# A change to a kernel

A Trainium2 kernel in raw Bass. Each change is traced through the code before it is run; then its result is given, and at the end why.

## The inputs

From the reference program:

~~~python
kernel_name = 'mk_xattn_seq_d1_seqx_r2_9a43aa'
~~~

The reference program's inputs, by name, type and shape:

~~~text
x: float32 [8, 512, 1024]
ctx_2048: float32 [8, 512, 1024]
mask_Bx1xSxS2_ff0: float32 [8, 1, 512, 512]
L0_xattn_Wq: float32 [1024, 1024]
L0_xattn_bq: float32 [1024]
L0_xattn_Wk: float32 [1024, 256]
L0_xattn_bk: float32 [256]
L0_xattn_Wv: float32 [1024, 256]
L0_xattn_bv: float32 [256]
L0_xattn_Wo: float32 [1024, 1024]
L0_xattn_bo: float32 [1024]
L0_xattn_gamma: float32 [1024]
L0_xattn_beta: float32 [1024]
~~~

## The kernel

This version passes the check below. Parts that the changes do not touch are left out, as marked.

~~~python
from contextlib import ExitStack
import concourse.bass as bass
from concourse import mybir
F32 = mybir.dt.float32
F32R = mybir.dt.float32r
ALU = mybir.AluOpType
ACT = mybir.ActivationFunctionType
P = 128
# ... lines 9 to 14 stand in the diff
        at.append((pos, len(at), entry))
    more = not (last and g == 7)
    mixed = 32 - HEAD - TAIL
    inner = 16 - HEAD - TAIL
    p2_at = list(range(HEAD)) + [HEAD + (mixed * (n + 1)) // (inner + 1) - 1 for n in range(inner)] + \
        list(range(32 - TAIL, 32))
    p1_at = [pos for pos in range(32) if pos not in p2_at]
    for i, x in enumerate(p2_at):
        put(x, "p2", i)
    if more:
        put(-0.5, "load_stack")
# ... lines 26 to 33 stand in the diff
    put(p2_at[7] + 0.1, "sums_out_before")
    for st in range(3):
        put(p2_at[4 * st + 5] + 0.1, "pv", st)
    if g == 0:
        for j in range(2):
# ... lines 39 to 46 stand in the diff
            put(14.6 + 4 * st, "mask_turn", st)
# ... lines 48 to 55 stand in the diff
            x = first + gap * d
            put(x, "x_turn", src, d)
            if d + 2 < 8:
# ... lines 59 to 110 stand in the diff
    KV = wk.shape[1]
    HD = 32
    NG = KV // HD
    GH = D // KV
    KD = D // P
    LT, ST = L // P, S // P
    SCALE = float(HD) ** -0.5
    EPS = 1e-6
    NB = B
    assert (L, S, GH * HD, NG, KD) == (512, 512, P, 8, 8)
# ... lines 121 to 158 stand in the diff
        def sem(name):
            return stack.enter_context(nc.semaphore(name))
        def dram(name, shape, dt):
            return nc.dram_tensor(name, shape, dt, kind="Internal").ap()
        q_hi_d = dram("q_hi_d", [NB * NG, P, L], F32)
        q_lo_d = dram("q_lo_d", [NB * NG, P, L], F32)
        k_hi_d = dram("k_hi_d", [NB * 2, P, S], F32)
        k_lo_d = dram("k_lo_d", [NB * 2, P, S], F32)
        o_d = dram("o_d", [NB * NG, P, L], F32)
        r_d = dram("r_d", [NB * NG, GH, L], F32)
        ri_d = dram("ri_d", [NB * NG, GH, L], F32)
        w_hi = sb("w_hi", [P, KD, D + 2 * KV], F32R)
        w_lo = sb("w_lo", [P, KD, D + 2 * KV], F32R)
        xT_hi = sb("xT_hi", [P, KD, L], F32R)
        xT_lo = sb("xT_lo", [P, KD, L], F32R)
        x_raw = sb("x_raw", [P, 2, L], F32)
        ident = sb("ident", [P, P], F32)
        ones = sb("ones", [P, HD], F32)
        bq_c = sb("bq_c", [P, NG], F32)
        bq_s = sb("bq_s", [P, NG], F32)
        bkv_c = sb("bkv_c", [P, 4], F32)
        eps_c = sb("eps_c", [P, 1], F32)
        row_max = sb("row_max", [P, 4 * GH], F32)
        shift = sb("shift", [P, 2 * 4 * GH], F32R)
        shift_rows = sb("shift_rows", [2 * 4 * GH, P], F32R)
        vT_sb = sb("vT_sb", [P, 2, S], F32)
# ... lines 185 to 187 left out
        with ExitStack() as first_part:
            def sb1(name, shape, dt):
                return sb(name, shape, dt, first_part)
            mask_l = sb1("mask_l", [P, LT, S], F32)
            mask_s = sb1("mask_s", [P, ST, L], F32)
            probs = sb1("probs", [P, 8, L], F32)
            q_stack = [sb1(f"q_stack{i}", [98, GH, L], F32R) for i in range(2)]
            k_stack = [sb1(f"k_stack{i}", [98, S], F32R) for i in range(2)]
            v_sb = sb1("v_sb", [P, ST, KV], F32)
            part = sb1("part", [P, L], F32)
# ... lines 198 to 205 left out
        bo_b = sb("bo_b", [P, D], F32)
        gamma_b = sb("gamma_b", [P, D], F32)
        beta_b = sb("beta_b", [P, D], F32)
        stats = sb("stats", [P, 2, 6], F32)
        mean_var = sb("mean_var", [P, 2], F32)
# ... lines 211 to 217 stand in the diff
        bias_scaled = sem("bias_scaled")
        w_in = [sem(f"w_in{i}") for i in range(8)]
        w_hi_done, w_lo_done = sem("w_hi_done"), sem("w_lo_done")
# ... lines 221 to 226 stand in the diff
        mask_in = sem("mask_in")
        stack_in = sem("stack_in")
        p1_done, max_done = sem("p1_done"), sem("max_done")
        neg_hi, neg_lo = sem("neg_hi"), sem("neg_lo")
        shift_in = sem("shift_in")
        p2_done, masked, exp_done = sem("p2_done"), sem("masked"), sem("exp_done")
        pv_done = sem("pv_done")
        acc_done, sum_done = sem("acc_done"), sem("sum_done")
        o_out, r_out, out_stored = sem("o_out"), sem("r_out"), sem("out_stored")
        wo_in = [sem("wo_in0"), sem("wo_in1")]
        wo_hi_done, wo_lo_done = sem("wo_hi_done"), sem("wo_lo_done")
        r_in, r_done, ri_stored = sem("r_in"), sem("r_done"), sem("ri_stored")
        rows_in = sem("rows_in")
        o_in = [sem(f"o_in{i}") for i in range(4)]
        normed, on_hi, on_lo = sem("normed"), sem("on_hi"), sem("on_lo")
        res_in = [sem("res_in0"), sem("res_in1")]
        res_bo = sem("res_bo")
        y_full, y_added = sem("y_full"), sem("y_added")
        y_stat, y_mv, y_std, y_rstd, y_cen = (sem(n) for n in ("y_stat", "y_mv", "y_std", "y_rstd", "y_cen"))
        z_done = sem("z_done")
        z_stored = [sem("z_stored0"), sem("z_stored1")]
# ... lines 248 to 252 left out
        def wait(eng, s, value):
            if not (isinstance(value, int) and value <= 0):
                eng.wait_ge(s, value)
# ... lines 256 to 259 left out
        def walk(eng, do):
# ... lines 261 to 265 left out
            with eng.Fori(1, NB - 1) as t:
                for g in range(NG):
                    for e in STEPS[g]:
                        do(t, g, e)
            for g in range(NG):
                for e in LAST[g]:
                    do(NB - 1, g, e)
        def group(t, g):
            return NG * t + g
        def first(t, g):
# ... lines 276 to 295 stand in the diff
            cut = NG * (NB - 1)
            r = (a[0:cut] if part == 0 else a[cut:NG * NB]).rearrange("g h l -> (g h l)")
            return r.rearrange("(p f) -> p f", p=P)
        def halves(odd):
            if odd:
                return w_hi[:, :, D:D + 512], w_lo[:, :, D:D + 512]
            return xT_hi[:, :, :], xT_lo[:, :, :]
        block = stack.enter_context(nc.Block())
        @block.sync
        def _(sp):
            def w_piece(n):
                if n < 16:
# ... lines 308 to 330 stand in the diff
                elif kind == "load_mask":
                    wait(sp, max_done, 128 * (t + 1))
                    sp.dma_start(mask_l[:, :, :], mask[t + 1, 0].rearrange("(a p) s -> p a s", p=P))\
                      .then_inc(mask_in, 16)
                elif kind == "split" and e[1] not in (2, 3) and not made_before(t, e):
                    m, nt = e[1], t - e[2]
                    sp.wait_ge(part_lo_done, split_no(nt, m))
                    hi_dst, lo_dst = (k_hi_d, k_lo_d) if m < 2 else (q_hi_d, q_lo_d)
                    row = 2 * (nt + 1) + m if m < 2 else NG * (nt + 1) + m - 4
                    sp.dma_start(hi_dst[row], part_hi[:, :].bitcast(F32)).then_inc(qk_stored, 16)
                    sp.dma_start(lo_dst[row], part[:, :]).then_inc(qk_stored, 16)
                elif kind == "load_stack":
                    G = group(t, g) + 1
                    b = (g + 1) % 2
                    nt, ng = (t, g + 1) if g + 1 < NG else (t + 1, 0)
                    counts = 16 * (G - 1), 32 * split_no(nt - 1, 4 + ng)
                    counted_ahead(sp, *counts)
                    wait(sp, p2_done, counts[0])
                    wait(sp, qk_stored, counts[1])
                    q_hi, q_lo = (a[G].rearrange("(h d) l -> d h l", h=GH) for a in (q_hi_d, q_lo_d))
                    kr = 2 * nt + ng // 4
                    k0 = HD * (ng % 4)
                    k_hi, k_lo = (a[kr][k0:k0 + HD, :] for a in (k_hi_d, k_lo_d))
                    for i, (q, k) in enumerate(((q_hi, k_hi), (q_lo, k_hi), (q_hi, k_lo))):
                        sp.dma_start(k_stack[b][HD * i:HD * (i + 1), :].bitcast(F32), k).then_inc(stack_in, 16)
                        sp.dma_start(q_stack[b][HD * i:HD * (i + 1), :, :].bitcast(F32), q).then_inc(stack_in, 16)
# ... lines 357 to 363 stand in the diff
                elif kind == "out_before" and not first(t, g):
                    store_o(group(t, g) - 1)
                elif kind == "sums_out_before" and not first(t, g):
                    store_r(group(t, g) - 1)
                elif kind == "wo_hi_lo":
# ... lines 369 to 371 left out
                    sp.dma_start(x_raw[:, n % 2, :], wo[(n // 2) * P:(n // 2 + 1) * P,
                                                        (n % 2) * 512:(n % 2 + 1) * 512]).then_inc(wo_in[n % 2], 16)
                elif kind == "recip":
                    sp.wait_ge(out_stored, 32 * NG * (NB - 1))
# ... lines 376 to 378 left out
            def store_o(G):
                sp.wait_ge(o_out, G + 1)
                sp.dma_start(o_d[G], out_sb[:, :]).then_inc(out_stored, 16)
            def store_r(G):
                sp.wait_ge(r_out, G + 1)
                sp.dma_start(r_d[G], out_sb[0:P:HD, :]).then_inc(out_stored, 16)
# ... lines 385 to 387 left out
            sp.wait_ge(out_stored, 32 * NG * NB)
# ... lines 389 to 392 left out
            def load_o(b, g):
                n = NG * b + g
                wait(sp, on_lo, n - 3)
# ... lines 396 to 399 left out
            def load_res(b, lt):
                T = LT * b + lt
                wait(sp, y_added, 2 * (T - 1))
# ... lines 403 to 436 left out
            sp.wait_ge(z_stored[0], 16 * 2 * NB)
            sp.wait_ge(z_stored[1], 16 * 2 * NB)
        @block.gpsimd
        def _(pool):
            nc.gpsimd.memset(ident[:, :], 0.0).then_inc(consts_ready, 1)
            nc.gpsimd.memset(ones[:, :], 1.0).then_inc(consts_ready, 1)
            nc.gpsimd.memset(eps_c[:, :], EPS).then_inc(consts_ready, 1)
            for i in range(2):
                pool.wait_ge(consts_ready, 3 + i)
                nc.gpsimd.memset(k_stack[i][96:98, :].bitcast(F32), 1.0).then_inc(consts_ready, 1)
# ... lines 447 to 449 left out
            def do(t, g, e):
                kind = e[0]
                if kind == "split" and e[1] not in (2, 3) and not made_before(t, e):
                    pool.wait_ge(part_hi_done, split_no(t - e[2], e[1]))
                    nc.gpsimd.tensor_tensor(part[:, :], part[:, :], part_hi[:, :].bitcast(F32), ALU.subtract)\
                      .then_inc(part_lo_done, 1)
                elif kind == "p2" and e[1] >= 4:
                    i = e[1]
                    G = group(t, g)
                    st, h = i // 4, i % 4
                    if st == 1 and h == 0:
                        wait(pool, sum_done, G)
                    if st >= 2:
                        pool.wait_ge(acc_done, 12 * G + 4 * (st - 2) + h + 1)
                    pool.wait_ge(exp_done, 16 * G + i + 1)
                    nc.gpsimd.tensor_tensor(acc[:, h, :], probs[:, h, :] if st == 1 else acc[:, h, :],
                                            probs[:, 4 * (st % 2) + h, :], ALU.add).then_inc(acc_done, 1)
                elif kind == "wo_hi_lo":
                    n = e[1]
                    pool.wait_ge(wo_hi_done, n + 1)
                    k, c = n // 2, (n % 2) * 512
                    nc.gpsimd.tensor_tensor(w_lo[:, k, c:c + 512], x_raw[:, n % 2, :],
                                            w_hi[:, k, c:c + 512].bitcast(F32), ALU.subtract).then_inc(wo_lo_done, 1)
            walk(pool, do)
            def lo(b, g, odd):
                n = NG * b + g
                _, d_lo = halves(odd)
                d_hi, _ = halves(odd)
                pool.wait_ge(on_hi, n + 1)
                nc.gpsimd.tensor_tensor(d_lo[:, g, :], o_raw[:, g % 4, :], d_hi[:, g, :].bitcast(F32),
                                        ALU.subtract).then_inc(on_lo, 1)
# ... lines 481 to 488 left out
            def batch_rows(b, odd, more):
                for lt in range(LT):
# ... lines 491 to 493 left out
                        lo(b + 1, 2 * lt + 1, 1 - odd)
            with pool.Fori(0, NB // 2 - 1) as p:
                batch_rows(2 * p, 0, True)
                batch_rows(2 * p + 1, 1, True)
            batch_rows(NB - 2, 0, True)
# ... lines 499 to 552 stand in the diff
                    act.wait_ge(masked, n + 1)
# ... lines 554 to 560 stand in the diff
                    out_r(group(t, g) - 1)
                elif kind == "wo_hi_lo":
# ... lines 563 to 569 stand in the diff
                wait(act, out_stored, 32 * G)
                nc.scalar.activation(out_sb[:, :], O_ps[:, :], ACT.Copy).then_inc(o_out, 1)
            def out_r(G):
                act.wait_ge(sum_done, G + 1)
                act.wait_ge(out_stored, 32 * G + 16)
                nc.scalar.activation(out_sb[:, :], R_ps[:, :], ACT.Copy).then_inc(r_out, 1)
            walk(act, do)
            out_o(NB * NG - 1)
            out_r(NB * NG - 1)
            def hi(b, g, odd):
                n = NG * b + g
                d_hi, _ = halves(odd)
                act.wait_ge(normed, n + 1)
                wait(act, y_full, 8 * (b - 1) if not (isinstance(b, int) and b == 0) else 0)
                nc.scalar.activation(d_hi[:, g, :], o_raw[:, g % 4, :], ACT.Copy).then_inc(on_hi, 1)
            def root(b, lt):
                T = LT * b + lt
                act.wait_ge(y_mv, T + 1)
                nc.scalar.activation(std[:, :], mean_var[:, 1:2], ACT.Sqrt, bias=eps_c[:, :]).then_inc(y_std, 1)
# ... lines 589 to 597 left out
            batch_rows(1, 1, True)
            with act.Fori(1, NB // 2 - 1) as p:
                batch_rows(2 * p, 0, True)
                batch_rows(2 * p + 1, 1, True)
            batch_rows(NB - 2, 0, True)
# ... lines 603 to 621 stand in the diff
                    h, lt = i // 4, i % 4
                    if i == 0:
                        dve.wait_ge(mask_in, 16 * (t + 2) if g == 7 else 16 * (t + 1))
# ... lines 625 to 631 stand in the diff
                    G = group(t, g) + 1
# ... lines 633 to 639 stand in the diff
                                                   in1=shift[:, 0:16].bitcast(F32), op0=ALU.mult, op1=ALU.subtract)\
                      .then_inc(neg_lo, 1)
                elif kind == "p2":
                    i = e[1]
# ... lines 644 to 652 stand in the diff
                    nc.vector.reciprocal(sums[:, 0:EARLY], sums[:, 0:EARLY]).then_inc(r_done, 1)
            walk(dve, do)
            dve.wait_ge(r_in, 32)
            nc.vector.reciprocal(sums[:, EARLY:], sums[:, EARLY:]).then_inc(r_done, 1)
            def norm(b, g):
# ... lines 658 to 663 left out
            def rows(b, lt):
# ... lines 665 to 667 left out
                for c in range(2):
                    dve.wait_ge(y_full, 2 * T + c + 1)
                    nc.vector.tensor_tensor(y_sb[:, i, c * 512:(c + 1) * 512], Y[2 * i + c][:, :],
                                            x_res[:, i, c * 512:(c + 1) * 512], ALU.add).then_inc(y_added, 1)
# ... lines 672 to 678 left out
                wait(dve, z_stored[i], 16 * (2 * b + lt // 2))
                nc.vector.scalar_tensor_tensor(out=z_sb[:, i, :], in0=y_sb[:, i, :], scalar=mean_var[:, 0:1],
                                               in1=gamma_b[:, :], op0=ALU.subtract, op1=ALU.mult).then_inc(y_cen, 1)
# ... lines 682 to 685 left out
                nc.vector.scalar_tensor_tensor(out=z_sb[:, i, :], in0=z_sb[:, i, :], scalar=rstd[:, :],
                                               in1=beta_b[:, :], op0=ALU.mult, op1=ALU.add).then_inc(z_done, 1)
# ... lines 688 to 694 left out
            with dve.Fori(1, NB - 1) as b:
                batch_rows(b, True)
            batch_rows(NB - 1, False)
        @block.tensor
        def _(pe):
            pe.wait_ge(consts_ready, 6)
            def do(t, g, e):
# ... lines 702 to 807 stand in the diff
                pe.wait_ge(on_lo, NG * (b + 1))
                for lt in range(LT):
                    T = LT * b + lt
                    i = lt % 2
                    for c in range(2):
                        if isinstance(b, int) and b == 0 and lt < 2:
                            pe.wait_ge(exp_done, 16 * NG * NB)
                            pe.wait_ge(max_done, 16 * NG * NB)
                        else:
                            pe.wait_ge(y_added, 2 * (T - 2) + c + 1)
                        for k in range(KD):
                            for n, (o, w) in enumerate(((d_hi, w_lo), (d_lo, w_hi), (d_hi, w_hi))):
                                mm = nc.tensor.matmul(Y[2 * i + c][:, :], o[:, k, lt * P:(lt + 1) * P],
                                                      w[:, k, c * 512:(c + 1) * 512],
                                                      start=(k == 0 and n == 0), stop=(k == KD - 1 and n == 2))
                        mm.then_inc(y_full, 1)
# ... lines 824 to 830 left out
def kernel(**inputs):
# ... lines 832 to 837 left out
    for name in _INS:
        a = _np.ascontiguousarray(inputs[name])
        arrays[f"in_{name}_dram"] = a
        args.append(nc.dram_tensor(f"in_{name}_dram", a.shape, _mybir.dt.from_np(a.dtype), kind="ExternalInput").ap())
    shape = inputs["x"].shape
    args.append(nc.dram_tensor("out_0_dram", shape, _mybir.dt.float32, kind="ExternalOutput").ap())
# ... lines 844 to 846 left out
~~~

## The check

Each version is built for the chip and then run in the instruction-level simulator with its race detector on. The run must end, and the outputs must be finite and agree with the reference within bounds. A version can fail by a data race, a semaphore race, a deadlock, NaN or inf, wrong values, a read of memory that it has not written, or a refusal by the build. The simulator fills memory that was never written with NaN and refuses most reads of bytes that still belong to an earlier tile.

## Change 1, to the kernel above

~~~diff
--- before.py
+++ after.py
@@ -9,6 +9,15 @@
 LOWEST = -3.4028234e38
 HEAD, TAIL = 5, 7
 FILL = 8
+PROJECT = {1: range(24, 60), 2: range(60, 96), 4: range(120, 162), 5: range(162, 204),
+           6: range(204, 246), 7: range(246, 288)}
+def places(count):
+    return [2.2 + 29.3 * n / (count - FILL) for n in range(count - FILL)] + [31.8] * FILL
+def finished(g):
+    if g in PROJECT:
+        at = places(len(PROJECT[g]))
+        return [(n // 24, at[n - PROJECT[g][0]]) for n in PROJECT[g] if n % 24 == 23]
+    return []
 def timeline(g, project, last):
     at = []
     def put(pos, *entry):
@@ -26,8 +35,8 @@
         for i, x in enumerate(p1_at):
             put(x, "p1", i)
         put(p1_at[-1] + 0.4, "shift_neg")
-        put(p2_at[-TAIL] + 0.6, "shift_turn")
-        put(p2_at[-TAIL + 1] + 0.6, "shift_out")
+        put(p2_at[-TAIL] + SHIFT[0], "shift_turn")
+        put(p2_at[-TAIL] + SHIFT[1], "shift_out")
     put(p2_at[1] + 0.1, "pv_before")
     put(p2_at[2] + 0.1, "out_before")
     put(p2_at[3] + 0.1, "sums_before")
@@ -39,8 +48,8 @@
             put(1.3 + j, "v_turn", j)
             put(2.2 + j, "v_out", j)
         for st in (2, 3):
-            put(6.6 + 2 * (st - 2), "mask_turn", st)
-            put(7.6 + 2 * (st - 2), "mask_out", st)
+            put(p2_at[7] + 0.6 + (st - 2), "mask_turn", st)
+            put(p2_at[7] + 1.5 + (st - 2), "mask_out", st)
     if g == 7 and more:
         put(-0.7, "load_mask")
         for st in (0, 1):
@@ -48,8 +57,8 @@
             put(16.6 + 4 * st, "mask_out", st)
     if project and g in (0, 3):
         src = g // 3
-        first = 11.0 if g == 0 else 3.0
-        gap = (31.0 - first - 1) / 8
+        first = 4.0 if g == 0 else 2.0
+        gap = (31.0 - first - 2) / 8
         for d in range(2):
             put(-0.4, "x_load", src, d)
         for d in range(8):
@@ -59,52 +68,72 @@
                 put(x + 0.01, "x_load", src, d + 2)
             put(x + 1.0, "x_hi", src, d)
             put(x + 1.5, "x_lo", src, d)
-    if project and g in (1, 2, 4, 5, 6, 7):
-        m = 2 * (g - 1) if g < 3 else 4 + 2 * (g - 4)
-        where = []
-        for pos in range(2, 32):
-            alone = pos < HEAD or pos >= 32 - TAIL
-            where += [pos + 0.5] * (2 if alone else 1)
-        where += [31.8] * FILL
-        where = sorted(where + where[HEAD:48])[:48] if len(where) < 48 else where[:24] + where[-24:]
-        for n in range(0, 48, 2):
-            put(where[n], "mm", m + n // 24, n % 24, n % 24 + 2)
-        put(where[23] + 0.7, "keep", m, 0)
-        put(where[23] + 1.4, "split", m, 0)
-    if g in (2, 3, 5, 6, 7, 0) and (project or g == 0):
-        m = {2: 1, 3: 3, 5: 5, 6: 7, 7: 9, 0: 11}[g]
-        back = 1 if g == 0 else 0
-        put(0.6, "keep", m, back)
-        put(1.2, "split", m, back)
+            put(min(x + 3.6, 31.8), "mm", 4 * src, 3 * d, 3 * d + 3)
+    if project and g in PROJECT:
+        where, steps = places(len(PROJECT[g])), PROJECT[g]
+        for n in range(0, len(steps), 2):
+            put(where[n], "mm", steps[n] // 24, steps[n] % 24, steps[n] % 24 + 2)
+    for m, x in ([(4 * (g // 3), 31.8)] if g in (0, 3) else finished(g)):
+        if project and x < 30:
+            put(x + 0.7, "keep", m, 0)
+            put(x + 1.4, "split", m, 0)
+    pg = (g - 1) % 8
+    for m, x in ([(4 * (pg // 3), 31.8)] if pg in (0, 3) else finished(pg)):
+        if (project or g == 0) and x >= 30:
+            put(0.6, "keep", m, 1 if g == 0 else 0)
+            put(1.2, "split", m, 1 if g == 0 else 0)
     if last and g in (1, 2, 3, 4):
         for n in range(4):
             put(4.5 + 7 * n, "wo_hi_lo", 4 * (g - 1) + n)
     if last and g == 5:
         put(3.5, "recip", 0)
-    return [e for _, _, e in sorted(at, key=lambda x: (x[0], x[1]))]
+    return with_banks([e for _, _, e in sorted(at, key=lambda x: (x[0], x[1]))])
+SHIFT = (0.6, 1.6)
+def with_banks(entries):
+    got, seen = [], []
+    for e in entries:
+        if e[0] in ("p1", "p2"):
+            n = len(seen)
+            got.append((e[0], e[1], n % 4, seen[n - 4] if n >= 4 else None))
+            seen.append((e[0], e[1]))
+        else:
+            got.append(e)
+    return got
 def prologue():
-    at = []
+    at = [("x_load", 0, 0), ("x_load", 0, 1)] + [("w_load", k) for k in range(8)]
+    at.append(("biases",))
     for src in range(2):
-        at += [("x_load", src, 0), ("x_load", src, 1)]
+        if src == 1:
+            at += [("x_load", src, 0), ("x_load", src, 1)]
         for d in range(8):
+            if src == 0:
+                at += [("w_split", d), ("w_load", d + 8)]
             at.append(("x_turn", src, d))
             if d + 2 < 8:
                 at.append(("x_load", src, d + 2))
             at += [("x_hi", src, d), ("x_lo", src, d)]
+            if d > 0:
+                at.append(("mm", 4 * src, 3 * d - 3, 3 * d))
+        at.append(("mm", 4 * src, 21, 24))
         if src == 0:
             at.append(("load_mask",))
-        for m in (range(4) if src == 0 else range(4, 12)):
+            for k in range(8, 24):
+                at.append(("w_split", k))
+                if k + 8 < 24:
+                    at.append(("w_load", k + 8))
+        at += [("keep", 4 * src, 0), ("split", 4 * src, 0)]
+        if src == 1:
+            at.append(("load_stack",))
+        for m in (range(1, 4) if src == 0 else range(5, 12)):
             at.append(("mm", m, 0, 24))
             at += [("keep", m, 0), ("split", m, 0)]
-            if m == 4:
-                at.append(("load_stack",))
             if m in (5, 6):
                 at += [("mask_turn", m - 5), ("mask_out", m - 5)]
-            if m >= 7:
-                at += [("p1", i) for i in range(4 * (m - 7), min(4 * (m - 6), 16))]
-            if m == 10:
+            if m >= 6:
+                at += [("p1", i) for i in range(4 * (m - 6), min(4 * (m - 5), 16))]
+            if m == 9:
                 at += [("shift_neg",), ("shift_turn",), ("shift_out",)]
-    return at
+    return with_banks(at)
 def attention_kernel(nc, x, ctx, mask, wq, bq, wk, bk, wv, bv, wo, bo, gamma, beta, out):
     B, L, D = x.shape
     S = ctx.shape[1]
@@ -121,38 +150,24 @@
     STEPS = [timeline(g, True, False) for g in range(NG)]
     LAST = [timeline(g, False, True) for g in range(NG)]
     FIRST = prologue()
-    def uses(entries, bank):
-        got = []
-        for e in entries:
-            if e[0] == "x_turn" and e[2] % 2 == bank:
-                got.append(e)
-            if bank == 0 and e[0] == "mm" and e[2] == 0:
-                got.append(("mm", e[1]))
-            if bank == 1 and e[0] in ("v_turn", "mask_turn"):
-                got.append(e)
-        return got
-    def spare1(steps):
+    def uses(steps, c):
         got = []
         for g, step in enumerate(steps):
             for e in step:
-                if e[0] == "shift_turn":
-                    got.append(("shift_turn", g))
-                else:
-                    got += uses([e], 1)
+                if c < 2 and e[0] == "mm" and e[2] == 0 and e[1] % 2 == c:
+                    got.append(("mm", e[1]))
+                elif c == 1 and e[0] in ("x_turn", "v_turn") or c == 2 and e[0] == "mask_turn":
+                    got.append(e)
+                elif c == 2 and e[0] == "shift_turn":
+                    got.append((e[0], g if len(steps) > 1 else NG - 1))
         return got
-    BODY0 = [u for step in STEPS for u in uses(step, 0)]
-    FIRST0 = uses(FIRST, 0)
-    BODY1, LAST1 = spare1(STEPS), spare1(LAST)
-    FIRST1 = [("shift_turn", NG - 1) if e[0] == "shift_turn" else e
-              for e in FIRST if e[0] == "shift_turn" or uses([e], 1)]
-    assert len(BODY0) == len(FIRST0) == 20
-    def use0(t, key):
-        return FIRST0.index(key) + 1 if isinstance(t, int) and t < 0 else 20 * (t + 1) + BODY0.index(key) + 1
-    def use1(t, key):
+    FIRST_USES = [uses([FIRST], c) for c in range(3)]
+    BODY_USES = [uses(STEPS, c) for c in range(3)]
+    def use(t, c, key):
         if isinstance(t, int) and t < 0:
-            return FIRST1.index(key) + 1
-        order = LAST1 if isinstance(t, int) and t == NB - 1 else BODY1
-        return len(FIRST1) + len(BODY1) * t + order.index(key) + 1
+            return FIRST_USES[c].index(key) + 1
+        order = uses(LAST, c) if isinstance(t, int) and t == NB - 1 else BODY_USES[c]
+        return len(FIRST_USES[c]) + len(BODY_USES[c]) * t + order.index(key) + 1
     with ExitStack() as stack:
         def sb(name, shape, dt, where=stack):
             return where.enter_context(nc.sbuf_tensor(name, shape, dt))
@@ -211,7 +226,7 @@
         std = sb("std", [P, 1], F32)
         rstd = sb("rstd", [P, 1], F32)
         bank = [stack.enter_context(nc.psum_tensor(f"bank{i}", [P, 512], F32)) for i in range(8)]
-        S1, S2, O_ps, R_ps, C = bank[0:2], bank[2:4], bank[4], bank[5], bank[6:8]
+        S, O_ps, R_ps, C = bank[0:4], bank[4], bank[5], bank[6:8]
         Y = bank[0:4]
         consts_ready = sem("consts_ready")
         biases_in = sem("biases_in")
@@ -221,6 +236,7 @@
         x_in = [sem("x_in0"), sem("x_in1")]
         c_full = [sem("c_full0"), sem("c_full1")]
         c_free = [sem("c_free0"), sem("c_free1")]
+        turn_done, turn_out = sem("turn_done"), sem("turn_out")
         x_hi_done = sem("x_hi_done")
         part_hi_done, part_lo_done = sem("part_hi_done"), sem("part_lo_done")
         qk_stored = sem("qk_stored")
@@ -276,20 +292,17 @@
             return isinstance(t, int) and t == 0 and g == 0
         def made_before(t, e):
             return isinstance(t, int) and t == 0 and e[2] == 1
-        def use_c(t, c, key):
-            return use0(t, key) if c == 0 else use1(t, key)
         def use_of_turn(t, src, d):
             if d >= 2:
-                return use_c(t, d % 2, ("x_turn", src, d - 2))
+                return use(t, 1, ("x_turn", src, d - 2))
             if src == 1:
-                return use_c(t, d % 2, ("x_turn", 0, d + 6))
+                return use(t, 1, ("x_turn", 0, d + 6))
             if isinstance(t, int) and t < 0:
                 return 0
-            return use_c(t - 1, d % 2, ("x_turn", 1, d + 6))
+            return use(t - 1, 1, ("x_turn", 1, d + 6))
         def mask_use(t, st):
-            if st < 2:
-                return use1(t - 1, ("mask_turn", st))
-            return use1(t, ("mask_turn", st))
+            return use(t - 1 if st < 2 else t, 2, ("mask_turn", st))
+        W_ORDER = list(range(16, 24)) + list(range(16))
         def w_place(n):
             return (n // 2, (n % 2) * 512) if n < 16 else (n - 16, D)
         def rows_of(a, part):
@@ -308,23 +321,22 @@
                     return [(slice(0, 512), wq[(n // 2) * P:(n // 2 + 1) * P, (n % 2) * 512:(n % 2 + 1) * 512])]
                 k = n - 16
                 return [(slice(0, KV), wk[k * P:(k + 1) * P, :]), (slice(KV, 2 * KV), wv[k * P:(k + 1) * P, :])]
-            order = list(range(16, 24)) + list(range(16))
-            for k, n in enumerate(order):
-                if k >= 8:
-                    sp.wait_ge(w_lo_done, k - 7)
-                for cols, src in w_piece(n):
-                    sp.dma_start(probs[:, k % 8, cols], src).then_inc(w_in[k % 8], 16)
-                if k == 0:
+            def do(t, g, e):
+                kind = e[0]
+                if kind == "w_load":
+                    k = e[1]
+                    wait(sp, w_lo_done, k - 7)
+                    for cols, src in w_piece(W_ORDER[k]):
+                        sp.dma_start(probs[:, k % 8, cols], src).then_inc(w_in[k % 8], 16)
+                elif kind == "biases":
                     with nc.allow_non_contiguous_dma(reason="bias columns, once"):
                         sp.dma_start(bq_c[:, :], bq.rearrange("(g p) -> p g", p=P)).then_inc(biases_in, 16)
                         sp.dma_start(bkv_c[:, 0:2], bk.rearrange("(g p) -> p g", p=P)).then_inc(biases_in, 16)
                         sp.dma_start(bkv_c[:, 2:4], bv.rearrange("(g p) -> p g", p=P)).then_inc(biases_in, 16)
-            def do(t, g, e):
-                kind = e[0]
-                if kind == "x_load":
+                elif kind == "x_load":
                     src, d = e[1], e[2]
                     before = use_of_turn(t, src, d)
-                    wait(sp, c_full[d % 2], before)
+                    wait(sp, c_full[1], before)
                     dram_in = (ctx, x)[src][t + 1].rearrange("(a p) d -> p a d", p=P)[:, :, d * P:(d + 1) * P]
                     sp.dma_start(x_raw[:, d % 2, :].rearrange("p (a d) -> p a d", a=LT), dram_in)\
                       .then_inc(x_in[d % 2], 16)
@@ -357,7 +369,7 @@
                 elif kind == "shift_out":
                     G = group(t, g) + 1
                     b = (g + 1) % 2
-                    wait(sp, c_free[1], use1(t, ("shift_turn", g)))
+                    wait(sp, turn_out, use(t, 2, ("shift_turn", g)))
                     for r in range(2):
                         sp.dma_start(q_stack[b][96 + r:97 + r, :, :].bitcast(F32),
                                      shift_rows[16 * r:16 * (r + 1), :].bitcast(F32)).then_inc(shift_in, 16)
@@ -499,54 +511,55 @@
             batch_rows(NB - 1, 1, False)
         @block.scalar
         def _(act):
-            order = list(range(16, 24)) + list(range(16))
-            count = [0] * 8
-            for k, n in enumerate(order):
-                count[k % 8] += 32 if n >= 16 else 16
-                act.wait_ge(w_in[k % 8], count[k % 8])
-                d, c = w_place(n)
-                nc.scalar.activation(w_hi[:, d, c:c + 512], probs[:, k % 8, :], ACT.Copy).then_inc(w_hi_done, 1)
-            act.wait_ge(biases_in, 48)
-            nc.scalar.mul(bq_s[:, :], bq_c[:, :], SCALE).then_inc(bias_scaled, 1)
-            act.wait_ge(bias_scaled, 1)
             def do(t, g, e):
                 kind = e[0]
-                if kind == "x_hi":
+                if kind == "w_split":
+                    k = e[1]
+                    n = W_ORDER[k]
+                    act.wait_ge(w_in[k % 8], 32 + 16 * (k // 8))
+                    d, c = w_place(n)
+                    nc.scalar.activation(w_hi[:, d, c:c + 512], probs[:, k % 8, :], ACT.Copy).then_inc(w_hi_done, 1)
+                elif kind == "biases":
+                    act.wait_ge(biases_in, 48)
+                    nc.scalar.mul(bq_s[:, :], bq_c[:, :], SCALE).then_inc(bias_scaled, 1)
+                    act.wait_ge(bias_scaled, 1)
+                elif kind == "x_hi":
                     src, d = e[1], e[2]
-                    act.wait_ge(c_full[d % 2], use_c(t, d % 2, ("x_turn", src, d)))
-                    nc.scalar.activation(xT_hi[:, d, :], C[d % 2][:, :], ACT.Copy).then_inc(x_hi_done, 1)
+                    act.wait_ge(c_full[1], use(t, 1, ("x_turn", src, d)))
+                    nc.scalar.activation(xT_hi[:, d, :], C[1][:, :], ACT.Copy).then_inc(x_hi_done, 1)
                 elif kind == "keep" and not made_before(t, e):
                     m, nt = e[1], t - e[2]
-                    act.wait_ge(c_full[0], use0(nt, ("mm", m)))
+                    c = m % 2
+                    act.wait_ge(c_full[c], use(nt, c, ("mm", m)))
                     if m in (2, 3):
-                        nc.scalar.activation(vT_sb[:, m - 2, :], C[0][:, :], ACT.Identity, bias=bkv_c[:, m:m + 1])\
-                          .then_inc(c_free[0], 1)
+                        nc.scalar.activation(vT_sb[:, m - 2, :], C[c][:, :], ACT.Identity, bias=bkv_c[:, m:m + 1])\
+                          .then_inc(c_free[c], 1)
                     else:
                         wait(act, qk_stored, 32 * (split_no(nt, m) - 1))
                         scale, bias = (1.0, bkv_c[:, m:m + 1]) if m < 2 else (SCALE, bq_s[:, m - 4:m - 3])
-                        nc.scalar.activation(part[:, :], C[0][:, :], ACT.Identity, scale=scale, bias=bias)\
-                          .then_inc(c_free[0], 1)
+                        nc.scalar.activation(part[:, :], C[c][:, :], ACT.Identity, scale=scale, bias=bias)\
+                          .then_inc(c_free[c], 1)
                 elif kind == "split" and e[1] not in (2, 3) and not made_before(t, e):
-                    act.wait_ge(c_free[0], use0(t - e[2], ("mm", e[1])))
+                    act.wait_ge(c_free[e[1] % 2], use(t - e[2], e[1] % 2, ("mm", e[1])))
                     nc.scalar.activation(part_hi[:, :], part[:, :], ACT.Copy).then_inc(part_hi_done, 1)
                 elif kind == "v_out":
                     j = e[1]
-                    act.wait_ge(c_full[1], use1(t, ("v_turn", j)))
+                    act.wait_ge(c_full[1], use(t, 1, ("v_turn", j)))
                     wait(act, pv_done, 4 * NG * t)
                     nc.scalar.activation(v_sb[:, :, j * P:(j + 1) * P],
                                          C[1][:, :].rearrange("p (s d) -> p s d", s=ST), ACT.Copy)\
                       .then_inc(c_free[1], 1)
                 elif kind == "mask_out":
                     st = e[1]
-                    act.wait_ge(c_full[1], use1(t, ("mask_turn", st)))
+                    act.wait_ge(turn_done, use(t, 2, ("mask_turn", st)))
                     nt = t + 1 if g == 7 else t
                     wait(act, masked, 128 * nt - 16 + 4 * st + 4 if not (isinstance(nt, int) and nt == 0) else 0)
-                    nc.scalar.activation(mask_s[:, st, :], C[1][:, :], ACT.Copy).then_inc(c_free[1], 1)
+                    nc.scalar.activation(mask_s[:, st, :], R_ps[:, :], ACT.Copy).then_inc(turn_out, 1)
                 elif kind == "shift_out":
                     G = group(t, g) + 1
-                    act.wait_ge(c_full[1], use1(t, ("shift_turn", g)))
+                    act.wait_ge(turn_done, use(t, 2, ("shift_turn", g)))
                     wait(act, shift_in, 32 * G)
-                    nc.scalar.activation(shift_rows[:, :], C[1][0:32, 0:P], ACT.Copy).then_inc(c_free[1], 1)
+                    nc.scalar.activation(shift_rows[:, :], R_ps[0:32, 0:P], ACT.Copy).then_inc(turn_out, 1)
                 elif kind == "p2":
                     i = e[1]
                     n = 16 * group(t, g) + i
@@ -554,7 +567,7 @@
                     wait(act, pv_done, 4 * group(t, g) + i // 4 - 1)
                     st, h = i // 4, i % 4
                     wait(act, acc_done, 12 * group(t, g) + (h - 7, h - 3, h + 1, h + 1)[st])
-                    nc.scalar.activation(probs[:, i % 8, :], S2[i % 2][:, :], ACT.Exp).then_inc(exp_done, 1)
+                    nc.scalar.activation(probs[:, i % 8, :], S[e[2]][:, :], ACT.Exp).then_inc(exp_done, 1)
                 elif kind == "out_before" and not first(t, g):
                     out_o(group(t, g) - 1)
                 elif kind == "sums_out_before" and not first(t, g):
@@ -563,7 +576,7 @@
                     n = e[1]
                     act.wait_ge(wo_in[n % 2], 16 * (n // 2 + 1))
                     k, c = n // 2, (n % 2) * 512
-                    act.wait_ge(c_full[0], 20 * NB)
+                    act.wait_ge(c_full[1], use(NB - 2, 1, ("mm", 11)))
                     nc.scalar.activation(w_hi[:, k, c:c + 512], x_raw[:, n % 2, :], ACT.Copy).then_inc(wo_hi_done, 1)
             def out_o(G):
                 act.wait_ge(pv_done, 4 * (G + 1))
@@ -603,19 +616,19 @@
             batch_rows(NB - 1, 1, False)
         @block.vector
         def _(dve):
-            order = list(range(16, 24)) + list(range(16))
-            for k, n in enumerate(order):
-                dve.wait_ge(w_hi_done, k + 1)
-                d, c = w_place(n)
-                nc.vector.tensor_tensor(w_lo[:, d, c:c + 512], probs[:, k % 8, :],
-                                        w_hi[:, d, c:c + 512].bitcast(F32), ALU.subtract).then_inc(w_lo_done, 1)
             def do(t, g, e):
                 kind = e[0]
-                if kind == "x_lo":
+                if kind == "w_split":
+                    k = e[1]
+                    dve.wait_ge(w_hi_done, k + 1)
+                    d, c = w_place(W_ORDER[k])
+                    nc.vector.tensor_tensor(w_lo[:, d, c:c + 512], probs[:, k % 8, :],
+                                            w_hi[:, d, c:c + 512].bitcast(F32), ALU.subtract).then_inc(w_lo_done, 1)
+                elif kind == "x_lo":
                     src, d = e[1], e[2]
                     dve.wait_ge(x_hi_done, x_hi_no(t, src, d))
-                    nc.vector.tensor_tensor(xT_lo[:, d, :], C[d % 2][:, :], xT_hi[:, d, :].bitcast(F32),
-                                            ALU.subtract).then_inc(c_free[d % 2], 1)
+                    nc.vector.tensor_tensor(xT_lo[:, d, :], C[1][:, :], xT_hi[:, d, :].bitcast(F32),
+                                            ALU.subtract).then_inc(c_free[1], 1)
                 elif kind == "p1":
                     i = e[1]
                     n = 16 * (group(t, g) + 1) + i
@@ -625,7 +638,7 @@
                     counted_ahead(dve, n + 1)
                     dve.wait_ge(w_hi_done, 24)
                     dve.wait_ge(p1_done, n + 1)
-                    nc.vector.tensor_tensor_reduce(out=S1[i % 2][:, :], in0=S1[i % 2][:, :], in1=mask_l[:, lt, :],
+                    nc.vector.tensor_tensor_reduce(out=S[e[2]][:, :], in0=S[e[2]][:, :], in1=mask_l[:, lt, :],
                                                    scale=1.0, scalar=LOWEST, op0=ALU.add, op1=ALU.max,
                                                    accum_out=row_max[:, i:i + 1]).then_inc(max_done, 1)
                 elif kind == "shift_neg":
@@ -633,7 +646,7 @@
                     dve.wait_ge(max_done, 16 * (G + 1))
                     if not (isinstance(t, int) and t < 0):
                         pt, pg = (t, g - 1) if g > 0 else (t - 1, NG - 1)
-                        dve.wait_ge(c_full[1], use1(pt, ("shift_turn", pg)))
+                        dve.wait_ge(turn_done, use(pt, 2, ("shift_turn", pg)))
                     nc.vector.tensor_scalar(shift[:, 0:16], row_max[:, :], -1.0, None, ALU.mult).then_inc(neg_hi, 1)
                     dve.wait_ge(neg_hi, G + 1)
                     nc.vector.scalar_tensor_tensor(out=shift[:, 16:32], in0=row_max[:, :], scalar=-1.0,
@@ -644,9 +657,9 @@
                     st = i // 4
                     n = 16 * group(t, g) + i
                     if g == 0 and i % 4 == 0:
-                        dve.wait_ge(c_free[1], mask_use(t, st))
+                        dve.wait_ge(turn_out, mask_use(t, st))
                     dve.wait_ge(p2_done, n + 1)
-                    nc.vector.tensor_tensor(S2[i % 2][:, :], S2[i % 2][:, :], mask_s[:, st, :], ALU.add)\
+                    nc.vector.tensor_tensor(S[e[2]][:, :], S[e[2]][:, :], mask_s[:, st, :], ALU.add)\
                       .then_inc(masked, 1)
                 elif kind == "recip":
                     dve.wait_ge(r_in, 16)
@@ -702,106 +715,114 @@
                 kind = e[0]
                 if kind == "x_turn":
                     src, d = e[1], e[2]
-                    c = d % 2
-                    n = use_c(t, c, ("x_turn", src, d))
-                    pe.wait_ge(x_in[c], 16 * (8 * (t + 1) + 4 * src + d // 2 + 1))
-                    wait(pe, c_free[c], n - 1)
+                    n = use(t, 1, e)
+                    pe.wait_ge(x_in[d % 2], 16 * (8 * (t + 1) + 4 * src + d // 2 + 1))
+                    wait(pe, c_free[1], n - 1)
                     for a in range(LT):
-                        mm = nc.tensor.transpose(C[c][:, a * P:(a + 1) * P], x_raw[:, c, a * P:(a + 1) * P],
+                        mm = nc.tensor.transpose(C[1][:, a * P:(a + 1) * P], x_raw[:, d % 2, a * P:(a + 1) * P],
                                                  ident[:, :])
-                    mm.then_inc(c_full[c], 1)
+                    mm.then_inc(c_full[1], 1)
                 elif kind == "mm":
                     m, a, b = e[1], e[2], e[3]
+                    c = m % 2
                     col = D + m * P if m < 4 else (m - 4) * P
                     if a == 0:
-                        if isinstance(t, int) and t == -1 and m == 0:
-                            pe.wait_ge(w_lo_done, 8)
                         if isinstance(t, int) and t == -1 and m == 4:
                             pe.wait_ge(w_lo_done, 24)
-                        wait(pe, c_free[0], use0(t, ("mm", m)) - 1)
-                        if m in (0, 4):
-                            for c in range(2):
-                                pe.wait_ge(c_free[c], use_c(t, c, ("x_turn", m // 4, 6 + c)))
+                        wait(pe, c_free[c], use(t, c, ("mm", m)) - 1)
+                    if m in (0, 4):
+                        if isinstance(t, int) and t == -1 and m == 0:
+                            pe.wait_ge(w_lo_done, a // 3 + 1)
+                        pe.wait_ge(c_free[1], use(t, 1, ("x_turn", m // 4, a // 3)))
                     for n in range(a, b):
                         d, part = n // 3, n % 3
                         w = (w_lo, w_hi, w_hi)[part]
                         xx = (xT_hi, xT_lo, xT_hi)[part]
-                        mm = nc.tensor.matmul(C[0][:, :], w[:, d, col:col + P], xx[:, d, :],
+                        mm = nc.tensor.matmul(C[c][:, :], w[:, d, col:col + P], xx[:, d, :],
                                               start=(n == 0), stop=(n == 23))
                     if b == 24:
-                        mm.then_inc(c_full[0], 1)
+                        mm.then_inc(c_full[c], 1)
                 elif kind == "v_turn":
                     j = e[1]
-                    n = use1(t, e)
+                    n = use(t, 1, e)
                     wait(pe, c_free[1], n - 1)
-                    if j == 0:
-                        pe.wait_ge(c_free[0], use0(t - 1, ("mm", 3)))
+                    pe.wait_ge(c_free[j % 2], use(t - 1, j % 2, ("mm", 2 + j)))
                     for s in range(ST):
                         mm = nc.tensor.transpose(C[1][:, s * P:(s + 1) * P], vT_sb[:, j, s * P:(s + 1) * P],
                                                  ident[:, :])
                     mm.then_inc(c_full[1], 1)
-                elif kind == "mask_turn":
-                    st = e[1]
-                    n = use1(t, e)
-                    wait(pe, c_free[1], n - 1)
-                    if st == 0:
-                        pe.wait_ge(mask_in, 16 * (t + 2))
-                    for a in range(LT):
-                        mm = nc.tensor.transpose(C[1][:, a * P:(a + 1) * P], mask_l[:, a, st * P:(st + 1) * P],
-                                                 ident[:, :])
-                    mm.then_inc(c_full[1], 1)
-                elif kind == "shift_turn":
-                    G = group(t, g) + 1
-                    wait(pe, c_free[1], use1(t, ("shift_turn", g)) - 1)
-                    pe.wait_ge(neg_lo, G + 1)
-                    nc.tensor.transpose(C[1][0:32, 0:P], shift[:, :].bitcast(F32), ident[:, :])\
-                      .then_inc(c_full[1], 1)
+                elif kind in ("mask_turn", "shift_turn"):
+                    n = use(t, 2, e if kind == "mask_turn" else (kind, g))
+                    wait(pe, turn_out, n - 1)
+                    wait(pe, r_out, group(t, g))
+                    if kind == "mask_turn":
+                        st = e[1]
+                        if st == 0:
+                            pe.wait_ge(mask_in, 16 * (t + 2))
+                        for a in range(LT):
+                            mm = nc.tensor.transpose(R_ps[:, a * P:(a + 1) * P],
+                                                     mask_l[:, a, st * P:(st + 1) * P], ident[:, :])
+                    else:
+                        pe.wait_ge(neg_lo, group(t, g) + 2)
+                        mm = nc.tensor.transpose(R_ps[0:32, 0:P], shift[:, :].bitcast(F32), ident[:, :])
+                    mm.then_inc(turn_done, 1)
                 elif kind == "p1":
                     i = e[1]
-                    G = group(t, g) + 1
                     b = (g + 1) % 2
                     h, lt = i // 4, i % 4
                     if i == 0:
-                        pe.wait_ge(stack_in, 96 * (G + 1))
-                    wait(pe, max_done, 16 * G + i - 1)
-                    nc.tensor.matmul(S1[i % 2][:, :], q_stack[b][0:96, h, lt * P:(lt + 1) * P], k_stack[b][0:96, :],
+                        pe.wait_ge(stack_in, 96 * (group(t, g) + 2))
+                    score_bank_free(t, g, e)
+                    nc.tensor.matmul(S[e[2]][:, :], q_stack[b][0:96, h, lt * P:(lt + 1) * P], k_stack[b][0:96, :],
                                      start=True, stop=True).then_inc(p1_done, 1)
                 elif kind == "p2":
                     i = e[1]
-                    G = group(t, g)
                     b = g % 2
                     st, h = i // 4, i % 4
                     if i == 0:
-                        pe.wait_ge(shift_in, 32 * (G + 1))
-                    wait(pe, exp_done, 16 * G + i - 1)
-                    nc.tensor.matmul(S2[i % 2][:, :], k_stack[b][0:98, st * P:(st + 1) * P], q_stack[b][0:98, h, :],
+                        pe.wait_ge(shift_in, 32 * (group(t, g) + 1))
+                    score_bank_free(t, g, e)
+                    nc.tensor.matmul(S[e[2]][:, :], k_stack[b][0:98, st * P:(st + 1) * P], q_stack[b][0:98, h, :],
                                      start=True, stop=True).then_inc(p2_done, 1)
                 elif kind == "pv":
                     pv(t, group(t, g), g, e[1])
                 elif kind == "sums_before" and not first(t, g):
-                    sums_over_keys(group(t, g) - 1)
+                    sums_over_keys(t, group(t, g) - 1, (g - 1) % NG)
                 elif kind == "pv_before" and not first(t, g):
                     pv(t, group(t, g) - 1, (g - 1) % NG, 3)
+            def score_bank_free(t, g, e):
+                G = group(t, g)
+                if e[3] is not None:
+                    if e[3][0] == "p1":
+                        pe.wait_ge(max_done, 16 * (G + 1) + e[3][1] + 1)
+                    else:
+                        pe.wait_ge(exp_done, 16 * G + e[3][1] + 1)
+                elif first(t, g):
+                    pe.wait_ge(max_done, 12 + e[2] + 1)
+                elif not (isinstance(t, int) and t < 0):
+                    pe.wait_ge(exp_done, 16 * G - 4 + e[2] + 1)
             def pv(t, G, g, st):
                 pe.wait_ge(exp_done, 16 * G + 4 * st + 4)
                 if st == 0:
                     wait(pe, o_out, G)
                     if g == 0:
-                        pe.wait_ge(c_free[1], use1(t, ("v_turn", 1)))
+                        pe.wait_ge(c_free[1], use(t, 1, ("v_turn", 1)))
                 for h in range(GH):
                     mm = nc.tensor.matmul(O_ps[HD * h:HD * (h + 1), :], v_sb[:, st, HD * g:HD * (g + 1)],
                                           probs[:, 4 * (st % 2) + h, :], start=(st == 0), stop=(st == ST - 1))
                 mm.then_inc(pv_done, 1)
-            def sums_over_keys(G):
+            def sums_over_keys(t, G, g):
                 pe.wait_ge(acc_done, 12 * (G + 1))
                 wait(pe, r_out, G)
+                if not (isinstance(t, int) and t == NB):
+                    pe.wait_ge(turn_out, use(t if g < NG - 1 else t - 1, 2, ("shift_turn", g)))
                 for h in range(GH):
                     mm = nc.tensor.matmul(R_ps[HD * h:HD * (h + 1), :], ones[:, :], acc[:, h, :],
                                           start=True, stop=True)
                 mm.then_inc(sum_done, 1)
             walk(pe, do)
             pv(NB - 1, NB * NG - 1, NG - 1, 3)
-            sums_over_keys(NB * NG - 1)
+            sums_over_keys(NB, NB * NG - 1, NG - 1)
             pe.wait_ge(wo_lo_done, 16)
             def batch_rows(b, odd):
                 d_hi, d_lo = halves(odd)
~~~

### Trace

1. The hunks, in order.
- Module top: `PROJECT`, `places`, `finished` set where the projection matmul pieces fall.
- `timeline`: shift entries move by `SHIFT`; g=0 mask turns move to `p2_at[7] + 0.6`; x turns start earlier; `mm` for m=0 and m=4 follows each x turn; keep/split are placed from `finished`.
- `with_banks` gives each p1/p2 one of four banks and its fourth predecessor.
- `prologue`: weight loads and splits become list entries.
- `use`: three counters, for C[0], C[1] and R_ps turns.
- PSUM: `S, O_ps, R_ps, C = bank[0:4], ...`, rebinding `S`.
- New semaphores `turn_done`, `turn_out`.
- SP, ACT, DVE: weight code moves into `do`; x turns use only C[1]; score work uses `S[e[2]]`; mask and shift evacuations read R_ps.
- PE: `mm` on C[m % 2], turns on R_ps behind `wait(pe, r_out, group(t, g))`, `score_bank_free`, and a `turn_out` wait in `sums_over_keys`.

2. Does rebinding `S` break an allocation? `k_hi_d`, `vT_sb`, `mask_l` and `k_stack` take their shapes from it earlier, and `ST` is computed at the top. Printed later uses mean the banks. Closed, as far as the printed lines go.

3. Weights in the prologue. `w_load` k waits `w_lo_done` at k-7, so k=8 waits for 1 and k=23 for 16. ACT waits 32+16*(k//8): k=0 gives 32 (two DMAs), k=8 gives 48, k=16 gives 64. One slot never has two rounds in flight, since its reload follows the subtract. `mm` m=0 with a=3d waits `w_lo_done` d+1, and `W_ORDER[d]` is piece 16+d, the columns from D of row block d. These counts close.

4. C[1] shared by turns and odd projections. FIRST order is eight x turns, m1, m3, eight x turns, m5, m7, m9, m11: 20 uses. BODY order is v0, v1, eight x turns, m1, m3, eight x turns, m5, m7, m9, m11: 22 uses. Each use opens with `wait(pe, c_free[1], n - 1)`, and exactly one of `x_lo`, `keep`, `v_out` answers it, so increments from DVE and ACT cannot overtake. In g=0 the m=11 keep stands at 0.6, the v turns at 1.3 and 2.3, the first x turn at 4.0. The order holds.

5. Could x_hi overwrite an xT block that a matmul still reads? `x_hi` waits for the x turn's `c_full[1]`, and that turn follows the earlier source's last matmul on PE. The Trainium skill's TensorE page states that MATMULs start and complete in program order. That settles the hazard.

6. The four score banks. With HEAD=5, TAIL=7: mixed=20, inner=4, so `p2_at` is 0,1,2,3,4, then 8,12,16,20, then 25..31. The last four of 32 scores are p2 12..15, in banks 0..3; the next group's first four wait `exp_done` 16G-4+bank+1, which names exactly those. The prologue ends with p1 12..15 in banks 0..3, matched by `max_done` 12+bank+1. Inside a group the wait names the fourth predecessor, p1 by `max_done` 16(G+1)+i+1 and p2 by `exp_done` 16G+i+1. No overwrite remains.

7. R_ps between sums and turns. Sums of G-1 are written by PE in group G at 3.1 and wait for the preceding `shift_turn`'s `turn_out`. A turn in group G waits `turn_out` n-1 and `r_out` >= G. `r_out` reaches G only when ACT runs `out_r(G-1)`, on `sums_out_before` of group G, at `p2_at[7] + 0.1` = 16.1. Does every turn stand after 16.1?
- g=0: mask turns at 16.6 and 17.6: after.
- Every g with `more`: `shift_turn` at 25.6: after.
- Prologue: group is -1, so the wait is skipped.
- g=7 with `more`: the untouched line `put(14.6 + 4 * st, "mask_turn", st)` gives st=0 at 14.6 and st=1 at 18.6. The first stands before 16.1.

8. Trace t=0, g=7. The group number is 7. At 14.6 PE reaches `mask_turn` 0 and issues `wait(pe, r_out, 7)`. `r_out` has been raised by `out_r(0)` to `out_r(5)`, in groups 1 to 6: value 6. The seventh increment is `out_r(6)`, ACT's entry at 16.1 of this same group.

9. Can ACT reach 16.1 while PE stands at 14.6? ACT takes its entries in list order. Before 16.1 it has p2 number 7, at 16.0: `act.wait_ge(masked, n + 1)` with n=16*7+7=119, so `masked` >= 120. DVE raises that after `dve.wait_ge(p2_done, 120)`. PE raises `p2_done` to 120 in its entry at 16.0, behind the `mask_turn` where it is stopped; p2 number 6, at 12.0, brought it only to 119. So PE waits for ACT, ACT for DVE, and DVE for PE.

10. Is there another source of `r_out`, or a way round? The printed increments are in `out_r` alone, called on `sums_out_before` and once after `walk` for the last group. The engine streams are separate but each is in order, so PE cannot step past its wait. The old version put these turns on C[1], without an `r_out` wait, so 14.6 was harmless there. The other waits of the turn do clear: `mask_in` 32 needs `load_mask` at -0.7, which needs `max_done` 128, reached in g=6. The cycle depends on no timing.

11. Remaining places. `keep` and `split` run in m order, each `keep` waiting for the previous stores through `qk_stored`. The `wo_hi_lo` wait on `c_full[1]` asks for the m=11 use of batch NB-2, which is reachable. `load_stack` in the prologue follows split 4, its third stored pair. In LAST, `more` is false at g=7, so no mask turn stands there; the stop comes already in the first full batch. Lines 261 to 265 of `walk` are left out, but batch 0 must run before `Fori(1, NB - 1)`.

12. Weighing: the race candidates at C[1], xT, the score banks and R_ps each have a closing wait. The cycle in group 7 of batch 0 is certain on every schedule and precedes any output. The forecast is a hang: PE at the first mask turn on `r_out` 7, ACT on `masked` 120, DVE on `p2_done` 120.

Verdict before the run: it deadlocks (chance of passing: 3 in 100).

### Result

The version deadlocked.

~~~text
DeadlockException: Deadlock detected!
simulate(): machine quiescent with 10 timeline(s) still parked — deadlock:
  Core 0: PE waits for ACT, ACT waits for DVE, DVE waits for PE.
  The program has branches, so an instruction said to be still to come may never run.
  Core 0: PE is stuck at I-10702 (EventSemaphore, just before kernel.py:763): r_out (Sem139) is 6 and must be >= 7. ACT I-3755 (Activation, kernel.py:588) would add 1, but comes 3 instructions after I-3751, where ACT is stuck; 17 more instructions would add to it.
  Core 0: ACT is stuck at I-3751 (EventSemaphore, just before kernel.py:570): masked (Sem133) is 119 and must be >= 120. DVE I-6946 (TensorTensor, kernel.py:662) would add 1, but comes 2 instructions after I-6944, where DVE is stuck; 264 more instructions would add to it.
  Core 0: DVE is stuck at I-6944 (CustomDveAnt, kernel.py:641): p1_done (Sem127) is 136 and must be >= 137. PE I-10708 (Matmult, kernel.py:776) would add 1, but comes 5 instructions after I-10702, where PE is stuck; 247 more instructions would add to it.
  Core 0: PL is stuck at I-1826 (TensorTensor, kernel.py:477): exp_done (Sem134) is 119 and must be >= 120. ACT I-3752 (Activation, kernel.py:570) would add
~~~

## Trying a fix

Steps 7 to 10 hold: PE parks on `r_out` 7 with 6, ACT on `masked` 120 with 119. Only DVE differs, at `p1_done` 137 with 136, still behind PE. The g == 7 `mask_turn` must stand after `sums_out_before`; dropping its `r_out` wait would expose unread sums.

~~~diff
--- before.py
+++ after.py
@@ -54,5 +54,5 @@
         put(-0.7, "load_mask")
         for st in (0, 1):
-            put(14.6 + 4 * st, "mask_turn", st)
+            put(p2_at[7] + 0.2 + 4 * st, "mask_turn", st)
             put(16.6 + 4 * st, "mask_out", st)
     if project and g in (0, 3):
~~~

The turns move to 16.2 and 20.2, after `sums_out_before` at 16.1 and before `shift_turn` at 25.6. Their evacuations stay at 16.6 and 20.6, so turn, evacuation and next turn remain in list order, and the use counts keep their order. `turn_out` and `r_out` still guard R_ps. The risk is a second fault hidden behind the first, in the last batch or in a left-out wait; the printed counts close. Chance of passing: 82 in 100.

The patched version passed the check.

The run confirms that a first `mask_turn` at 16.2, after `sums_out_before` at 16.1, ends the cycle; the patched version was not run on a chip. It cures the fault and keeps the turns on `R_ps` with their `r_out` wait. It gives up room before each `mask_out`: 0.4 of a position instead of 2. The second turn also moves, from 18.6 to 20.2, which the fault did not need.

## Why change 1 failed

The rule, from the code: an in-order stream may not wait for an increment that another stream issues only after work that depends on a later entry of the first. Before the change, the turn at 14.6 wrote `C[1]` and had no `r_out` wait, so its place relative to `sums_out_before` did not matter. The Trainium skill's page on debugging hangs names unsatisfiable semaphore waits as a cause, so a chip would be expected to hang too (not run).

The trace in hindsight. Steps 7 to 9 decided it: the placement that the diff leaves at 14.6, and the evacuation that ACT cannot reach.

Step 12, "DVE on `p2_done` 120", is false. DVE stops at `p1` 8, at position 15, which step 9 passed over on the way to `p2` 7 at 16; its wait asks for 16*8 + 9 = 137. The cycle of three engines is the same.

Step 4, "20 uses", is false: 8 + 2 + 8 + 4 = 22. Its "22 uses" for BODY is false too: 2 + 8 + 2 + 8 + 4 = 24. Step 1, "shift entries move by `SHIFT`", is false: `shift_turn` stays at 25.6 and `shift_out` at 26.6, as before. Step 11, "each `keep`", is too wide: for m 2 and 3 `keep` writes `vT_sb` with no `qk_stored` wait. None of these bears on the hang.

Step 7's prologue line rests on left-out lines of `walk`. The patched version keeps the new banks and counters and passes the simulator's check.

To carry over. When a change adds a wait to an in-order stream, such as a wait for the evacuation of a shared PSUM bank, check that the awaited increment does not depend on a later entry of that stream. Check this for every group, including placements that the diff leaves untouched.
